# A change to a kernel

A Trainium2 kernel in Tile for eight cores. Each change is traced through the code before it is run; then its result is given, and at the end why.

## The inputs

From the reference program:

~~~python
kernel_name = 'mk_decoder_postln_d1_seqx_r8_1e65b5'
~~~

The reference program's inputs, by name, type and shape, before any split over the cores:

~~~text
x: bfloat16 [4, 512, 128]
ctx_1024: bfloat16 [4, 77, 128]
L0_attn_Wq: bfloat16 [128, 128]
L0_attn_bq: bfloat16 [128]
L0_attn_Wk: bfloat16 [128, 128]
L0_attn_bk: bfloat16 [128]
L0_attn_Wv: bfloat16 [128, 128]
L0_attn_bv: bfloat16 [128]
L0_attn_Wo: bfloat16 [128, 128]
L0_attn_bo: bfloat16 [128]
L0_attn_beta: bfloat16 [16]
L0_xattn_projection: bfloat16 [32, 128]
L0_ffn_gate_w: bfloat16 [128, 8]
L0_ffn_sh_gate: bfloat16 [128, 256]
L0_ffn_sh_up: bfloat16 [128, 256]
L0_ffn_sh_down: bfloat16 [256, 128]
L0_ffn_rt_gate: bfloat16 [8, 128, 256]
L0_ffn_rt_up: bfloat16 [8, 128, 256]
L0_ffn_rt_down: bfloat16 [8, 256, 128]
~~~

## The kernel

This version passes the check below.

~~~python
import math
from concourse import mybir
BF = mybir.dt.bfloat16
F32 = mybir.dt.float32
U32 = mybir.dt.uint32
AF = mybir.ActivationFunctionType
ALU = mybir.AluOpType
AX = mybir.AxisListType
def input_shard_spec():
    return {"x": (None, ("core_a", "core_b", "hbm"), None)}
def kernel(tc, ins, outs):
    nc = tc.nc
    out = outs[0]
    S, NB, D = 4, 64, 128
    EPS = 1e-5
    L = "L0_attn_"
    G = "L0_ffn_"
    from contextlib import ExitStack
    with ExitStack() as st:
        cst = st.enter_context(tc.sbuf_pool(name="cst", bufs=1))
        wk = st.enter_context(tc.sbuf_pool(name="wk", bufs=1))
        ps = st.enter_context(tc.psum_pool(name="ps", bufs=1))
        def sb(shape, dt, name):
            return cst.tile(shape, dt, name=name)
        xt = [sb([128, D], BF, f"xt{t}") for t in range(2)]
        xv = ins["x"].rearrange("s b d -> (s b) d")
        nc.sync.dma_start(out=xt[0][:], in_=xv[0:128, :])
        wraw = sb([128, 4, D], BF, "wraw")
        nc.scalar.dma_start(out=wraw[:, 0, :], in_=ins[L + "Wq"][:, :])
        nc.sync.dma_start(out=wraw[:, 1, :], in_=ins[L + "Wk"][:, :])
        nc.sync.dma_start(out=xt[1][:], in_=xv[128:256, :])
        nc.sync.dma_start(out=wraw[:, 2, :], in_=ins[L + "Wv"][:, :])
        nc.sync.dma_start(out=wraw[:, 3, :], in_=ins[L + "Wo"][:, :])
        par = sb([128, 5], BF, "par")
        def col(ap):
            return ap.rearrange("(p o) -> p o", o=1)
        beta = ins[L + "beta"]
        nc.gpsimd.dma_start(
            out=par[:, 0:1],
            in_=beta.rearrange("(h o) -> h o", o=1).unsqueeze(1).to_broadcast([16, 8, 1]),
        )
        for i, n in enumerate(("bq", "bk", "bv", "bo")):
            nc.gpsimd.dma_start(out=par[:, i + 1 : i + 2], in_=col(ins[L + n]))
        ctx = sb([77, S, D], BF, "ctx")
        nc.gpsimd.dma_start(out=ctx[:], in_=ins["ctx_1024"].rearrange("s l d -> l s d"))
        praw = sb([32, D], BF, "praw")
        nc.gpsimd.dma_start(out=praw[:], in_=ins["L0_xattn_projection"][:, :])
        gw = sb([128, 8], BF, "gw")
        nc.sync.dma_start(out=gw[:], in_=ins[G + "gate_w"][:, :])
        shg = sb([128, 2, 256], BF, "shg")
        nc.sync.dma_start(out=shg[:, 0, :], in_=ins[G + "sh_gate"][:, :])
        nc.sync.dma_start(out=shg[:, 1, :], in_=ins[G + "sh_up"][:, :])
        wg = sb([128, 8, 256], BF, "wg")
        wu = sb([128, 8, 256], BF, "wu")
        wd = sb([128, 9, 2, D], BF, "wd")
        nc.sync.dma_start(out=wg[:], in_=ins[G + "rt_gate"].rearrange("e h i -> h e i"))
        nc.sync.dma_start(out=wu[:], in_=ins[G + "rt_up"].rearrange("e h i -> h e i"))
        nc.sync.dma_start(
            out=wd[:, 8, :, :], in_=ins[G + "sh_down"].rearrange("(p c) h -> p c h", c=2)
        )
        nc.sync.dma_start(
            out=wd[:, 0:8, :, :],
            in_=ins[G + "rt_down"].rearrange("e (p c) h -> p e c h", c=2),
        )
        nc.scalar.preload_act_table_set("natural_log_exp_and_others")
        ident = sb([128, 128], BF, "ident")
        nc.gpsimd.memset(ident[:], 0.0)
        nc.gpsimd.affine_select(
            out=ident[:], in_=ident[:], pattern=[[-1, 128]], compare_op=ALU.not_equal,
            fill=1.0, base=0, channel_multiplier=1,
        )
        cen = sb([128, 128], BF, "cen")
        nc.vector.tensor_scalar(
            out=cen[:], in0=ident[:], scalar1=-1.0 / 128, scalar2=None, op0=ALU.add
        )
        blk = sb([128, 16, 8], BF, "blk")
        nc.gpsimd.memset(blk[:], 1.0)
        nc.gpsimd.affine_select(
            out=blk[:], in_=blk[:], pattern=[[-8, 16], [0, 8]], compare_op=ALU.is_ge,
            fill=0.0, base=0, channel_multiplier=1,
        )
        nc.gpsimd.affine_select(
            out=blk[:], in_=blk[:], pattern=[[8, 16], [0, 8]], compare_op=ALU.is_ge,
            fill=0.0, base=7, channel_multiplier=-1,
        )
        blkm = blk[:].rearrange("p a b -> p (a b)")
        smask = sb([128, 256], BF, "smask")
        nc.vector.memset(smask[:], -1e30)
        for s in range(S):
            nc.vector.memset(smask[32 * s : 32 * s + 32, 64 * s : 64 * s + 64], 0.0)
        epst = sb([128, 1], F32, "epst")
        nc.vector.memset(epst[:], EPS)
        kscale = 2.0 ** -18 / (1e-6 * math.sqrt(32.0))
        lnk = sb([128, 1], F32, "lnk")
        nc.vector.memset(lnk[:], math.log(kscale))
        ones1 = sb([1, 128], BF, "ones1")
        nc.vector.memset(ones1[:], 1.0)
        epsrow = sb([1, 129], BF, "epsrow")
        nc.vector.memset(epsrow[:, 0:128], 0.0)
        nc.vector.memset(epsrow[:, 128:129], 2.0 ** -18)
        iota8 = sb([128, 8], F32, "iota8")
        nc.gpsimd.iota(
            iota8[:], pattern=[[1, 8]], base=0, channel_multiplier=0,
            allow_small_or_imprecise_dtypes=True,
        )
        rfkp = sb([77, S, 128], BF, "rfkp")
        nc.vector.memset(rfkp[:], 0.0)
        parf = sb([128, 5], F32, "parf")
        nc.scalar.activation(out=parf[:, 0:1], in_=par[:, 0:1], func=AF.Exp, scale=-1.0)
        nc.vector.tensor_scalar(
            out=parf[:, 0:1], in0=parf[:, 0:1], scalar1=1.0 / math.sqrt(8.0), scalar2=None,
            op0=ALU.mult,
        )
        nc.vector.tensor_copy(parf[:, 1:5], par[:, 1:5])
        def psum(shape, dt, name, tag, bufs):
            return ps.tile(shape, dt, name=name, tag=tag, bufs=bufs)
        xT = sb([128, 256], BF, "xT")
        wT = sb([128, 4, 128], BF, "wT")
        px = psum([128, 256], BF, "px", "sm", 3)
        pw = psum([128, 3, 128], BF, "pw", "sm", 3)
        for t in range(2):
            nc.tensor.transpose(px[:, 128 * t : 128 * t + 128], xt[t][:], ident[:])
        nc.vector.tensor_copy(xT[:], px[:])
        for i in range(3):
            nc.tensor.transpose(pw[:, i, :], wraw[:, i, :], ident[:])
        nc.scalar.copy(wT[:, 0:3, :], pw[:])
        pwo = psum([128, 128], F32, "pwo", "sm", 3)
        nc.tensor.matmul(pwo[:], lhsT=wraw[:, 3, :], rhs=cen[:], start=True, stop=True)
        qT = sb([128, 4, NB], BF, "qT")
        kT = sb([128, 4, NB], BF, "kT")
        vT = sb([128, 4, NB], BF, "vT")
        pq = psum([128, 4, NB], F32, "pq", "sm", 3)
        nc.tensor.matmul(pq[:], lhsT=wT[:, 0, :], rhs=xT[:], start=True, stop=True)
        pk = psum([128, 4, NB], F32, "pk", "sm", 3)
        nc.tensor.matmul(pk[:], lhsT=wT[:, 1, :], rhs=xT[:], start=True, stop=True)
        nc.vector.tensor_scalar(
            out=qT[:], in0=pq[:], scalar1=parf[:, 1:2], scalar2=parf[:, 0:1],
            op0=ALU.add, op1=ALU.mult,
        )
        nc.scalar.activation(out=kT[:], in_=pk[:], func=AF.Identity, bias=parf[:, 2:3])
        pv_ = psum([128, 4, NB], F32, "pv", "sm", 3)
        nc.tensor.matmul(pv_[:], lhsT=wT[:, 2, :], rhs=xT[:], start=True, stop=True)
        nc.scalar.activation(out=vT[:], in_=pv_[:], func=AF.Identity, bias=parf[:, 3:4])
        nc.vector.tensor_copy(wT[:, 3, :], pwo[:])
        ctxT = sb([128, S, 77], BF, "ctxT")
        pct = psum([128, S, 78], BF, "pct", "sm", 3)
        for s in range(S):
            nc.tensor.transpose(pct[:, s, 0:77], ctx[:, s, :], ident[0:77, 0:77])
        nc.scalar.copy(ctxT[:], pct[:, :, 0:77])
        ppj = psum([128, 32], BF, "ppj", "sm", 3)
        nc.tensor.transpose(ppj[:], praw[:], ident[0:32, 0:32])
        pjT = sb([128, S, 32], BF, "pjT")
        nc.vector.tensor_copy(pjT[:], ppj[:].unsqueeze(1).to_broadcast([128, S, 32]))
        pj1 = pjT[:, 0, :]
        isd = 1.0 / math.sqrt(128.0)
        psc = psum([77, S, 32], F32, "psc", "sm", 3)
        pcc = psum([77, S, 128], F32, "pcc", "sm", 3)
        for s in range(S):
            nc.tensor.matmul(psc[:, s, :], lhsT=ctxT[:, s, :], rhs=pj1, start=True, stop=True)
        for s in range(S):
            nc.tensor.matmul(pcc[:, s, :], lhsT=ctxT[:, s, :], rhs=cen[:], start=True, stop=True)
        for s in range(S):
            nc.scalar.activation(
                out=rfkp[:, s, 32 * s : 32 * s + 32], in_=psc[:, s, :], func=AF.Exp,
                scale=isd, bias=lnk[0:77, :],
            )
        cc1 = sb([77, S, 129], BF, "cc1")
        nc.vector.memset(cc1[:, :, 128:129], 1.0)
        nc.scalar.copy(cc1[:, :, 0:128], pcc[:])
        pkv = psum([128, 129], F32, "pkv", "sm", 3)
        for s in range(S):
            nc.tensor.matmul(
                pkv[:], lhsT=rfkp[:, s, :], rhs=cc1[:, s, :], start=(s == 0), stop=(s == 3)
            )
        kvc = sb([128, 129], BF, "kvc")
        nc.vector.tensor_copy(kvc[:], pkv[:])
        aT = sb([128, 4, NB], BF, "aT")
        def attn(i):
            n = i + 1
            prod = wk.tile([128, n, NB], BF, name=f"prod{i}")
            nc.vector.tensor_tensor(
                out=prod[:], in0=qT[:, i : i + 1, :].to_broadcast([128, n, NB]),
                in1=kT[:, 0:n, :], op=ALU.mult,
            )
            sc = psum([128, n, NB], F32, f"sc{i}", "sm", 3)
            nc.tensor.matmul(sc[:], lhsT=blkm, rhs=prod[:], start=True, stop=True)
            nm = wk.tile([128, NB], BF, name=f"nm{i}")
            nc.vector.tensor_reduce(
                out=nm[:], in_=sc[:].rearrange("p j b -> p b j"), axis=AX.X, op=ALU.max,
                negate=True,
            )
            nc.tensor.matmul(
                sc[:], lhsT=ident[:], rhs=nm[:].unsqueeze(1).to_broadcast([128, n, NB]),
                start=False, stop=True, skip_group_check=True,
            )
            p = wk.tile([128, n, NB], BF, name=f"p{i}")
            nc.scalar.activation(out=p[:], in_=sc[:], func=AF.Exp)
            pv = wk.tile([128, n, NB], BF, name=f"pvv{i}")
            nc.vector.tensor_tensor(out=pv[:], in0=p[:], in1=vT[:, 0:n, :], op=ALU.mult)
            lo = psum([128, 2, NB], F32, f"lo{i}", "sm", 3)
            for j in range(n):
                nc.tensor.matmul(
                    lo[:, 0, :], lhsT=ident[:], rhs=p[:, j, :], start=(j == 0), stop=(j == n - 1)
                )
            for j in range(n):
                nc.tensor.matmul(
                    lo[:, 1, :], lhsT=ident[:], rhs=pv[:, j, :], start=(j == 0), stop=(j == n - 1)
                )
            r = wk.tile([128, NB], F32, name=f"r{i}")
            nc.vector.reciprocal(r[:], lo[:, 0, :])
            nc.vector.tensor_tensor(out=aT[:, i, :], in0=lo[:, 1, :], in1=r[:], op=ALU.mult)
        def rstd(v, name):
            lv = wk.tile([128, 1], F32, name="lv" + name)
            nc.scalar.activation(out=lv[:], in_=v, func=AF.Ln, bias=epst[:])
            r = wk.tile([128, 1], F32, name="rs" + name)
            nc.scalar.activation(out=r[:], in_=lv[:], func=AF.Exp, scale=-0.5)
            return r
        def front(t):
            c0 = 128 * t
            xp = psum([128, 128], F32, f"xp{t}", "sm", 3)
            nc.tensor.matmul(xp[:], lhsT=xT[:, c0 : c0 + 128], rhs=cen[:], start=True, stop=False)
            nc.tensor.matmul(
                xp[:], lhsT=par[:, 4:5].to_broadcast([128, 128]), rhs=cen[:], start=False, stop=False
            )
            nc.tensor.matmul(
                xp[:], lhsT=aT[:, 2 * t : 2 * t + 2, :].rearrange("p a b -> p (a b)"),
                rhs=wT[:, 3, :], start=False, stop=True,
            )
            junk = wk.tile([128, 128], BF, name=f"junk{t}")
            v1 = wk.tile([128, 1], F32, name=f"v1{t}")
            nc.scalar.activation(
                out=junk[:], in_=xp[:], func=AF.Square, scale=isd, accum_out=v1[:]
            )
            r1 = rstd(v1[:], f"a{t}")
            x1b = wk.tile([128, 128], BF, name=f"x1b{t}")
            nc.vector.tensor_scalar(
                out=x1b[:], in0=xp[:], scalar1=r1[:], scalar2=None, op0=ALU.mult
            )
            x1 = wk.tile([128, 128], F32, name=f"x1{t}")
            nc.vector.tensor_scalar(
                out=x1[:], in0=xp[:], scalar1=r1[:], scalar2=None, op0=ALU.mult
            )
            pt = psum([128, 128], BF, f"pt{t}", "sm", 3)
            nc.tensor.transpose(pt[:], x1b[:], ident[:])
            x1T = wk.tile([128, 128], BF, name=f"x1T{t}")
            nc.vector.tensor_copy(x1T[:], pt[:])
            prf = psum([128, 128], F32, f"prf{t}", "sm", 3)
            nc.tensor.matmul(prf[:], lhsT=ident[:], rhs=smask[:, c0 : c0 + 128], start=True, stop=False)
            nc.tensor.matmul(
                prf[:], lhsT=pjT[:].rearrange("p a b -> p (a b)"), rhs=x1T[:], start=False, stop=True
            )
            rfq = wk.tile([128, 128], BF, name=f"rfq{t}")
            nc.scalar.activation(out=rfq[:], in_=prf[:], func=AF.Exp, scale=isd)
            po = psum([128, 129], F32, f"po{t}", "sm", 3)
            nc.tensor.matmul(po[:], lhsT=ones1[:], rhs=epsrow[:], start=True, stop=False)
            nc.tensor.matmul(po[:], lhsT=rfq[:], rhs=kvc[:], start=False, stop=True)
            rn = wk.tile([128, 1], F32, name=f"rn{t}")
            nc.vector.reciprocal(rn[:], po[:, 128:129])
            xp2 = wk.tile([128, 128], F32, name=f"xp2{t}")
            nc.vector.scalar_tensor_tensor(
                out=xp2[:], in0=po[:, 0:128], scalar=rn[:], in1=x1[:], op0=ALU.mult, op1=ALU.add
            )
            return xp2
        def route(t, xp2):
            hl = wk.tile([128, 2, 128], BF, name=f"hl{t}")
            nc.scalar.copy(hl[:, 0, :], xp2[:])
            nc.vector.tensor_tensor(
                out=hl[:, 1, :], in0=xp2[:], in1=hl[:, 0, :], op=ALU.subtract
            )
            v2 = wk.tile([128, 1], F32, name=f"v2{t}")
            junk = wk.tile([128, 128], BF, name=f"junk2{t}")
            nc.scalar.activation(
                out=junk[:], in_=xp2[:], func=AF.Square, scale=isd, accum_out=v2[:]
            )
            r2 = rstd(v2[:], f"b{t}")
            ph = psum([128, 2, 128], BF, f"ph{t}", "sm", 3)
            for k in range(2):
                nc.tensor.transpose(ph[:, k, :], hl[:, k, :], ident[:])
            hlT = wk.tile([128, 2, 128], BF, name=f"hlT{t}")
            nc.vector.tensor_copy(hlT[:], ph[:])
            plg = psum([128, 8], F32, f"plg{t}", "sm", 3)
            for k in range(2):
                nc.tensor.matmul(plg[:], lhsT=hlT[:, k, :], rhs=gw[:], start=(k == 0), stop=(k == 1))
            mx = wk.tile([128, 8], F32, name=f"mx{t}")
            nc.vector.max(out=mx[:], in_=plg[:])
            ix = wk.tile([128, 8], U32, name=f"ix{t}")
            nc.vector.max_index(out=ix[:], in_max=mx[:], in_values=plg[:])
            ixf = wk.tile([128, 1], F32, name=f"ixf{t}")
            nc.vector.tensor_copy(ixf[:], ix[:, 0:1])
            oh = wk.tile([128, 8], BF, name=f"oh{t}")
            nc.vector.tensor_scalar(
                out=oh[:], in0=iota8[:], scalar1=ixf[:], scalar2=None, op0=ALU.is_equal
            )
            pm = psum([128, 8, 128], F32, f"pm{t}", "big", 1)
            for e in range(8):
                nc.tensor.matmul(
                    pm[:, e, :], lhsT=oh[:, e : e + 1].to_broadcast([128, 128]), rhs=ident[:],
                    start=True, stop=True,
                )
            mb = wk.tile([128, 8, 128], BF, name=f"mb{t}")
            nc.scalar.copy(mb[:, 0:4, :], pm[:, 0:4, :])
            nc.vector.tensor_copy(mb[:, 4:8, :], pm[:, 4:8, :])
            x2b = wk.tile([128, 128], BF, name=f"x2b{t}")
            nc.vector.tensor_scalar(
                out=x2b[:], in0=xp2[:], scalar1=r2[:], scalar2=None, op0=ALU.mult
            )
            zn = wk.tile([128, 1], F32, name=f"zn{t}")
            nc.vector.tensor_scalar(
                out=zn[:], in0=mx[:, 0:1], scalar1=r2[:], scalar2=-1.0, op0=ALU.mult, op1=ALU.mult
            )
            ez = wk.tile([128, 1], F32, name=f"ez{t}")
            nc.scalar.activation(out=ez[:], in_=zn[:], func=AF.Exp)
            den = wk.tile([128, 1], F32, name=f"den{t}")
            nc.vector.tensor_scalar(
                out=den[:], in0=ez[:], scalar1=1.0, scalar2=None, op0=ALU.add
            )
            scr = wk.tile([128, 1], F32, name=f"scr{t}")
            nc.vector.reciprocal(scr[:], den[:])
            xs = wk.tile([128, 128], BF, name=f"xs{t}")
            nc.vector.tensor_scalar(
                out=xs[:], in0=xp2[:], scalar1=r2[:], scalar2=scr[:], op0=ALU.mult, op1=ALU.mult
            )
            px2 = psum([128, 2, 128], BF, f"px2{t}", "sm", 3)
            nc.tensor.transpose(px2[:, 0, :], x2b[:], ident[:])
            nc.tensor.transpose(px2[:, 1, :], xs[:], ident[:])
            x2T = wk.tile([128, 2, 128], BF, name=f"x2T{t}")
            nc.vector.tensor_copy(x2T[:], px2[:])
            xm = wk.tile([128, 8, 128], BF, name=f"xm{t}")
            nc.vector.tensor_tensor(
                out=xm[:], in0=x2T[:, 1:2, :].to_broadcast([128, 8, 128]), in1=mb[:], op=ALU.mult
            )
            return x2T, mb, xm
        def swiglu(t, pgu, nm):
            sg = wk.tile([128, 2, 128], BF, name=f"sg{nm}{t}")
            nc.scalar.activation(out=sg[:], in_=pgu[:, 0, :, :], func=AF.Silu)
            a = wk.tile([128, 2, 128], BF, name=f"a{nm}{t}")
            nc.vector.tensor_tensor(out=a[:], in0=sg[:], in1=pgu[:, 1, :, :], op=ALU.mult)
            return a
        def ffn_up(t, x2T, mb, xm):
            psh = psum([128, 2, 2, 128], F32, f"psh{t}", "gu", 2)
            for k in range(2):
                for c in range(2):
                    nc.tensor.matmul(
                        psh[:, k, c, :], lhsT=shg[:, k, c::2], rhs=x2T[:, 0, :], start=True, stop=True
                    )
            ash = swiglu(t, psh, "s")
            pgu = psum([128, 2, 2, 128], F32, f"pgu{t}", "gu", 2)
            for k, w in enumerate((wg, wu)):
                for c in range(2):
                    for e in range(8):
                        nc.tensor.matmul(
                            pgu[:, k, c, :], lhsT=w[:, e, c::2], rhs=xm[:, e, :],
                            start=(e == 0), stop=(e == 7),
                        )
            art = swiglu(t, pgu, "r")
            am = wk.tile([128, 8, 2, 128], BF, name=f"am{t}")
            for h in range(2):
                nc.vector.tensor_tensor(
                    out=am[:, 4 * h : 4 * h + 4],
                    in0=art[:].unsqueeze(1).to_broadcast([128, 4, 2, 128]),
                    in1=mb[:, 4 * h : 4 * h + 4, :].unsqueeze(2).to_broadcast([128, 4, 2, 128]),
                    op=ALU.mult,
                )
            return ash, am
        mine = sb([128, 2, 128], BF, "mine")
        every = sb([128, 2, 8, 128], BF, "every")
        def ffn_down(t, x2T, ash, am):
            py = psum([128, 128], F32, f"py{t}", "y", 1)
            nc.tensor.matmul(py[:], lhsT=x2T[:, 0, :], rhs=ident[:], start=True, stop=False)
            for c in range(2):
                nc.tensor.matmul(py[:], lhsT=ash[:, c, :], rhs=wd[:, 8, c, :], start=False, stop=False)
            for e in range(8):
                for c in range(2):
                    nc.tensor.matmul(
                        py[:], lhsT=am[:, e, c, :], rhs=wd[:, e, c, :],
                        start=False, stop=(e == 7 and c == 1),
                    )
            bs = wk.tile([128, 6], F32, name=f"bs{t}")
            nc.vector.bn_stats(out=bs[:], in_=py[:])
            mv = wk.tile([128, 2], F32, name=f"mv{t}")
            nc.vector.bn_aggr(out=mv[:], in_=bs[:])
            r3 = rstd(mv[:, 1:2], f"c{t}")
            nc.vector.tensor_scalar(
                out=mine[:, t, :], in0=py[:], scalar1=mv[:, 0:1], scalar2=r3[:],
                op0=ALU.subtract, op1=ALU.mult,
            )
        attn(1)
        attn(2)
        nc.vector.tensor_copy(aT[:, 0, :], vT[:, 0, :])
        xpa = front(0)
        attn(3)
        ra = route(0, xpa)
        xpb = front(1)
        rb = route(1, xpb)
        nc.scalar.preload_act_table_set("silu_and_others")
        ua = ffn_up(0, *ra)
        ub = ffn_up(1, *rb)
        nc.scalar.preload_act_table_set("natural_log_exp_and_others")
        ffn_down(0, ra[0], *ua)
        ffn_down(1, rb[0], *ub)
        with tc.collective(replica_groups=[list(range(8))], shared_outs=[every[:]], sems=2) as cc:
            for t in range(2):
                cc.remote_dma_broadcast_einops(
                    every[:, t, :, :], mine[:, t, :], remote_sem=cc.sems[t], repeat="R p f -> S p R f"
                )
            for t in range(2):
                cc.wait_inc(cc.sems[t], 16, acquire=[every[:, t, :, :]])
        for t in range(2):
            for sl in range(2):
                nc.sync.dma_start(
                    out=out[2 * t + sl, :, :].rearrange("(r b) d -> b r d", r=8),
                    in_=every[64 * sl : 64 * sl + 64, t, :, :],
                )
~~~

## The check

Each version is built for the chip and then run in the instruction-level simulator with its race detector on. The run must end, and the outputs must be finite and agree with the reference within bounds. A version can fail by a data race, a semaphore race, a deadlock, NaN or inf, wrong values, a read of memory that it has not written, or a refusal by the build. The simulator fills memory that was never written with NaN and refuses most reads of bytes that still belong to an earlier tile. Tile gives a tile its slot at its first write; tiles of one tag take their slots in the order in which the code first writes them, while other ready work may be reordered; a deadlock over slots is found when the kernel is built.

## Change 1, to the kernel above

~~~diff
--- before.py
+++ after.py
@@ -20,33 +20,57 @@
         cst = st.enter_context(tc.sbuf_pool(name="cst", bufs=1))
         wk = st.enter_context(tc.sbuf_pool(name="wk", bufs=1))
         ps = st.enter_context(tc.psum_pool(name="ps", bufs=1))
+        ET = mybir.EngineType
+        st.enter_context(
+            tc.manual_schedule(engines={ET.PE, ET.DVE, ET.Activation, ET.Pool, ET.SP})
+        )
         def sb(shape, dt, name):
             return cst.tile(shape, dt, name=name)
-        xt = [sb([128, D], BF, f"xt{t}") for t in range(2)]
-        xv = ins["x"].rearrange("s b d -> (s b) d")
-        nc.sync.dma_start(out=xt[0][:], in_=xv[0:128, :])
+        xt = sb([128, 2, D], BF, "xt")
+        nc.sync.dma_start(
+            out=xt[:], in_=ins["x"].rearrange("s b d -> (s b) d").rearrange("(t p) d -> p t d", p=128)
+        )
         wraw = sb([128, 4, D], BF, "wraw")
         nc.scalar.dma_start(out=wraw[:, 0, :], in_=ins[L + "Wq"][:, :])
         nc.sync.dma_start(out=wraw[:, 1, :], in_=ins[L + "Wk"][:, :])
-        nc.sync.dma_start(out=xt[1][:], in_=xv[128:256, :])
-        nc.sync.dma_start(out=wraw[:, 2, :], in_=ins[L + "Wv"][:, :])
-        nc.sync.dma_start(out=wraw[:, 3, :], in_=ins[L + "Wo"][:, :])
         par = sb([128, 5], BF, "par")
         def col(ap):
             return ap.rearrange("(p o) -> p o", o=1)
+        nc.scalar.dma_start(out=par[:, 1:2], in_=col(ins[L + "bq"]))
+        nc.sync.dma_start(out=par[:, 2:3], in_=col(ins[L + "bk"]))
+        nc.sync.dma_start(out=wraw[:, 2, :], in_=ins[L + "Wv"][:, :])
+        nc.sync.dma_start(out=wraw[:, 3, :], in_=ins[L + "Wo"][:, :])
+        ctx = sb([77, S, 129], BF, "ctx")
+        nc.sync.dma_start(out=ctx[:, :, 0:128], in_=ins["ctx_1024"].rearrange("s l d -> l s d"))
+        nc.scalar.preload_act_table_set("natural_log_exp_and_others")
+        ident = sb([128, 128], BF, "ident")
+        nc.vector.memset(ident[:], 0.0)
+        nc.gpsimd.affine_select(
+            out=ident[:], in_=ident[:], pattern=[[-1, 128]], compare_op=ALU.not_equal,
+            fill=1.0, base=0, channel_multiplier=1,
+        )
         beta = ins[L + "beta"]
         nc.gpsimd.dma_start(
             out=par[:, 0:1],
             in_=beta.rearrange("(h o) -> h o", o=1).unsqueeze(1).to_broadcast([16, 8, 1]),
         )
-        for i, n in enumerate(("bq", "bk", "bv", "bo")):
-            nc.gpsimd.dma_start(out=par[:, i + 1 : i + 2], in_=col(ins[L + n]))
-        ctx = sb([77, S, D], BF, "ctx")
-        nc.gpsimd.dma_start(out=ctx[:], in_=ins["ctx_1024"].rearrange("s l d -> l s d"))
+        blk = sb([128, 16, 8], BF, "blk")
+        nc.vector.memset(blk[:], 1.0)
+        nc.gpsimd.affine_select(
+            out=blk[:], in_=blk[:], pattern=[[-8, 16], [0, 8]], compare_op=ALU.is_ge,
+            fill=0.0, base=0, channel_multiplier=1,
+        )
+        nc.gpsimd.affine_select(
+            out=blk[:], in_=blk[:], pattern=[[8, 16], [0, 8]], compare_op=ALU.is_ge,
+            fill=0.0, base=7, channel_multiplier=-1,
+        )
+        blkm = blk[:].rearrange("p a b -> p (a b)")
+        nc.gpsimd.dma_start(out=par[:, 3:4], in_=col(ins[L + "bv"]))
+        nc.gpsimd.dma_start(out=par[:, 4:5], in_=col(ins[L + "bo"]))
         praw = sb([32, D], BF, "praw")
         nc.gpsimd.dma_start(out=praw[:], in_=ins["L0_xattn_projection"][:, :])
         gw = sb([128, 8], BF, "gw")
-        nc.sync.dma_start(out=gw[:], in_=ins[G + "gate_w"][:, :])
+        nc.gpsimd.dma_start(out=gw[:], in_=ins[G + "gate_w"][:, :])
         shg = sb([128, 2, 256], BF, "shg")
         nc.sync.dma_start(out=shg[:, 0, :], in_=ins[G + "sh_gate"][:, :])
         nc.sync.dma_start(out=shg[:, 1, :], in_=ins[G + "sh_up"][:, :])
@@ -62,28 +86,8 @@
             out=wd[:, 0:8, :, :],
             in_=ins[G + "rt_down"].rearrange("e (p c) h -> p e c h", c=2),
         )
-        nc.scalar.preload_act_table_set("natural_log_exp_and_others")
-        ident = sb([128, 128], BF, "ident")
-        nc.gpsimd.memset(ident[:], 0.0)
-        nc.gpsimd.affine_select(
-            out=ident[:], in_=ident[:], pattern=[[-1, 128]], compare_op=ALU.not_equal,
-            fill=1.0, base=0, channel_multiplier=1,
-        )
-        cen = sb([128, 128], BF, "cen")
-        nc.vector.tensor_scalar(
-            out=cen[:], in0=ident[:], scalar1=-1.0 / 128, scalar2=None, op0=ALU.add
-        )
-        blk = sb([128, 16, 8], BF, "blk")
-        nc.gpsimd.memset(blk[:], 1.0)
-        nc.gpsimd.affine_select(
-            out=blk[:], in_=blk[:], pattern=[[-8, 16], [0, 8]], compare_op=ALU.is_ge,
-            fill=0.0, base=0, channel_multiplier=1,
-        )
-        nc.gpsimd.affine_select(
-            out=blk[:], in_=blk[:], pattern=[[8, 16], [0, 8]], compare_op=ALU.is_ge,
-            fill=0.0, base=7, channel_multiplier=-1,
-        )
-        blkm = blk[:].rearrange("p a b -> p (a b)")
+        iota8 = sb([128, 8], U32, "iota8")
+        nc.gpsimd.iota(iota8[:], pattern=[[1, 8]], base=0, channel_multiplier=0)
         smask = sb([128, 256], BF, "smask")
         nc.vector.memset(smask[:], -1e30)
         for s in range(S):
@@ -98,83 +102,58 @@
         epsrow = sb([1, 129], BF, "epsrow")
         nc.vector.memset(epsrow[:, 0:128], 0.0)
         nc.vector.memset(epsrow[:, 128:129], 2.0 ** -18)
-        iota8 = sb([128, 8], F32, "iota8")
-        nc.gpsimd.iota(
-            iota8[:], pattern=[[1, 8]], base=0, channel_multiplier=0,
-            allow_small_or_imprecise_dtypes=True,
-        )
-        rfkp = sb([77, S, 128], BF, "rfkp")
+        rfkp = sb([77, S, 160], BF, "rfkp")
         nc.vector.memset(rfkp[:], 0.0)
+        nc.vector.memset(ctx[:, :, 128:129], 1.0)
+        cen = sb([128, 128], BF, "cen")
+        nc.vector.tensor_scalar(
+            out=cen[:], in0=ident[:], scalar1=-1.0 / 128, scalar2=None, op0=ALU.add
+        )
+        identf = sb([128, 128], F32, "identf")
+        nc.vector.tensor_copy(identf[:], ident[:])
+        isd = 1.0 / math.sqrt(128.0)
+        def psum(shape, dt, name, tag, bufs):
+            return ps.tile(shape, dt, name=name, tag=tag, bufs=bufs)
+        def sm(shape, dt, name):
+            return psum(shape, dt, name, "sm", 4)
+        def gu(shape, dt, name):
+            return psum(shape, dt, name, "gu", 3)
+        xT = sb([128, 256], BF, "xT")
+        wT = sb([128, 4, 128], BF, "wT")
+        px = sm([128, 256], BF, "px")
+        pw = sm([128, 2, 128], BF, "pw")
+        pw2 = sm([128, 128], BF, "pw2")
+        pwo = psum([128, 128], F32, "pwo", "y", 1)
+        for t in range(2):
+            nc.tensor.transpose(px[:, 128 * t : 128 * t + 128], xt[:, t, :], ident[:])
+        nc.vector.tensor_copy(xT[:], px[:])
+        for i in range(2):
+            nc.tensor.transpose(pw[:, i, :], wraw[:, i, :], ident[:])
+        nc.scalar.copy(wT[:, 0:2, :], pw[:])
         parf = sb([128, 5], F32, "parf")
         nc.scalar.activation(out=parf[:, 0:1], in_=par[:, 0:1], func=AF.Exp, scale=-1.0)
         nc.vector.tensor_scalar(
             out=parf[:, 0:1], in0=parf[:, 0:1], scalar1=1.0 / math.sqrt(8.0), scalar2=None,
             op0=ALU.mult,
         )
-        nc.vector.tensor_copy(parf[:, 1:5], par[:, 1:5])
-        def psum(shape, dt, name, tag, bufs):
-            return ps.tile(shape, dt, name=name, tag=tag, bufs=bufs)
-        xT = sb([128, 256], BF, "xT")
-        wT = sb([128, 4, 128], BF, "wT")
-        px = psum([128, 256], BF, "px", "sm", 3)
-        pw = psum([128, 3, 128], BF, "pw", "sm", 3)
-        for t in range(2):
-            nc.tensor.transpose(px[:, 128 * t : 128 * t + 128], xt[t][:], ident[:])
-        nc.vector.tensor_copy(xT[:], px[:])
-        for i in range(3):
-            nc.tensor.transpose(pw[:, i, :], wraw[:, i, :], ident[:])
-        nc.scalar.copy(wT[:, 0:3, :], pw[:])
-        pwo = psum([128, 128], F32, "pwo", "sm", 3)
-        nc.tensor.matmul(pwo[:], lhsT=wraw[:, 3, :], rhs=cen[:], start=True, stop=True)
+        nc.vector.tensor_copy(parf[:, 1:3], par[:, 1:3])
         qT = sb([128, 4, NB], BF, "qT")
         kT = sb([128, 4, NB], BF, "kT")
         vT = sb([128, 4, NB], BF, "vT")
-        pq = psum([128, 4, NB], F32, "pq", "sm", 3)
-        nc.tensor.matmul(pq[:], lhsT=wT[:, 0, :], rhs=xT[:], start=True, stop=True)
-        pk = psum([128, 4, NB], F32, "pk", "sm", 3)
+        pq = sm([128, 3, NB], F32, "pq")
+        nc.tensor.matmul(pq[:], lhsT=wT[:, 0, :], rhs=xT[:, 64:256], start=True, stop=True)
+        pk = sm([128, 4, NB], F32, "pk")
         nc.tensor.matmul(pk[:], lhsT=wT[:, 1, :], rhs=xT[:], start=True, stop=True)
+        nc.tensor.transpose(pw2[:], wraw[:, 2, :], ident[:])
+        nc.tensor.matmul(pwo[:], lhsT=wraw[:, 3, :], rhs=cen[:], start=True, stop=True)
         nc.vector.tensor_scalar(
-            out=qT[:], in0=pq[:], scalar1=parf[:, 1:2], scalar2=parf[:, 0:1],
+            out=qT[:, 1:4, :], in0=pq[:], scalar1=parf[:, 1:2], scalar2=parf[:, 0:1],
             op0=ALU.add, op1=ALU.mult,
         )
         nc.scalar.activation(out=kT[:], in_=pk[:], func=AF.Identity, bias=parf[:, 2:3])
-        pv_ = psum([128, 4, NB], F32, "pv", "sm", 3)
-        nc.tensor.matmul(pv_[:], lhsT=wT[:, 2, :], rhs=xT[:], start=True, stop=True)
-        nc.scalar.activation(out=vT[:], in_=pv_[:], func=AF.Identity, bias=parf[:, 3:4])
-        nc.vector.tensor_copy(wT[:, 3, :], pwo[:])
-        ctxT = sb([128, S, 77], BF, "ctxT")
-        pct = psum([128, S, 78], BF, "pct", "sm", 3)
-        for s in range(S):
-            nc.tensor.transpose(pct[:, s, 0:77], ctx[:, s, :], ident[0:77, 0:77])
-        nc.scalar.copy(ctxT[:], pct[:, :, 0:77])
-        ppj = psum([128, 32], BF, "ppj", "sm", 3)
-        nc.tensor.transpose(ppj[:], praw[:], ident[0:32, 0:32])
-        pjT = sb([128, S, 32], BF, "pjT")
-        nc.vector.tensor_copy(pjT[:], ppj[:].unsqueeze(1).to_broadcast([128, S, 32]))
-        pj1 = pjT[:, 0, :]
-        isd = 1.0 / math.sqrt(128.0)
-        psc = psum([77, S, 32], F32, "psc", "sm", 3)
-        pcc = psum([77, S, 128], F32, "pcc", "sm", 3)
-        for s in range(S):
-            nc.tensor.matmul(psc[:, s, :], lhsT=ctxT[:, s, :], rhs=pj1, start=True, stop=True)
-        for s in range(S):
-            nc.tensor.matmul(pcc[:, s, :], lhsT=ctxT[:, s, :], rhs=cen[:], start=True, stop=True)
-        for s in range(S):
-            nc.scalar.activation(
-                out=rfkp[:, s, 32 * s : 32 * s + 32], in_=psc[:, s, :], func=AF.Exp,
-                scale=isd, bias=lnk[0:77, :],
-            )
-        cc1 = sb([77, S, 129], BF, "cc1")
-        nc.vector.memset(cc1[:, :, 128:129], 1.0)
-        nc.scalar.copy(cc1[:, :, 0:128], pcc[:])
-        pkv = psum([128, 129], F32, "pkv", "sm", 3)
-        for s in range(S):
-            nc.tensor.matmul(
-                pkv[:], lhsT=rfkp[:, s, :], rhs=cc1[:, s, :], start=(s == 0), stop=(s == 3)
-            )
-        kvc = sb([128, 129], BF, "kvc")
-        nc.vector.tensor_copy(kvc[:], pkv[:])
+        nc.scalar.copy(wT[:, 2, :], pw2[:])
         aT = sb([128, 4, NB], BF, "aT")
+        pv_ = sm([128, 4, NB], F32, "pv")
         def attn(i):
             n = i + 1
             prod = wk.tile([128, n, NB], BF, name=f"prod{i}")
@@ -182,8 +161,9 @@
                 out=prod[:], in0=qT[:, i : i + 1, :].to_broadcast([128, n, NB]),
                 in1=kT[:, 0:n, :], op=ALU.mult,
             )
-            sc = psum([128, n, NB], F32, f"sc{i}", "sm", 3)
+            sc = sm([128, n, NB], F32, f"sc{i}")
             nc.tensor.matmul(sc[:], lhsT=blkm, rhs=prod[:], start=True, stop=True)
+            yield
             nm = wk.tile([128, NB], BF, name=f"nm{i}")
             nc.vector.tensor_reduce(
                 out=nm[:], in_=sc[:].rearrange("p j b -> p b j"), axis=AX.X, op=ALU.max,
@@ -195,29 +175,37 @@
             )
             p = wk.tile([128, n, NB], BF, name=f"p{i}")
             nc.scalar.activation(out=p[:], in_=sc[:], func=AF.Exp)
+            yield
             pv = wk.tile([128, n, NB], BF, name=f"pvv{i}")
             nc.vector.tensor_tensor(out=pv[:], in0=p[:], in1=vT[:, 0:n, :], op=ALU.mult)
-            lo = psum([128, 2, NB], F32, f"lo{i}", "sm", 3)
+            l = gu([128, NB], F32, f"l{i}")
             for j in range(n):
                 nc.tensor.matmul(
-                    lo[:, 0, :], lhsT=ident[:], rhs=p[:, j, :], start=(j == 0), stop=(j == n - 1)
+                    l[:], lhsT=ident[:], rhs=p[:, j, :], start=(j == 0), stop=(j == n - 1)
                 )
+            o = gu([128, NB], F32, f"o{i}")
             for j in range(n):
                 nc.tensor.matmul(
-                    lo[:, 1, :], lhsT=ident[:], rhs=pv[:, j, :], start=(j == 0), stop=(j == n - 1)
+                    o[:], lhsT=ident[:], rhs=pv[:, j, :], start=(j == 0), stop=(j == n - 1)
                 )
+            ll = wk.tile([128, NB], F32, name=f"ll{i}")
+            nc.scalar.activation(out=ll[:], in_=l[:], func=AF.Ln)
             r = wk.tile([128, NB], F32, name=f"r{i}")
-            nc.vector.reciprocal(r[:], lo[:, 0, :])
-            nc.vector.tensor_tensor(out=aT[:, i, :], in0=lo[:, 1, :], in1=r[:], op=ALU.mult)
+            nc.scalar.activation(out=r[:], in_=ll[:], func=AF.Exp, scale=-1.0)
+            yield
+            nc.vector.tensor_tensor(out=aT[:, i, :], in0=o[:], in1=r[:], op=ALU.mult)
+            yield
         def rstd(v, name):
             lv = wk.tile([128, 1], F32, name="lv" + name)
             nc.scalar.activation(out=lv[:], in_=v, func=AF.Ln, bias=epst[:])
             r = wk.tile([128, 1], F32, name="rs" + name)
             nc.scalar.activation(out=r[:], in_=lv[:], func=AF.Exp, scale=-0.5)
             return r
-        def front(t):
+        mine = sb([128, 2, 128], BF, "mine")
+        every = sb([128, 2, 8, 128], BF, "every")
+        def half(t):
             c0 = 128 * t
-            xp = psum([128, 128], F32, f"xp{t}", "sm", 3)
+            xp = psum([128, 128], F32, f"xp{t}", "sm", 4)
             nc.tensor.matmul(xp[:], lhsT=xT[:, c0 : c0 + 128], rhs=cen[:], start=True, stop=False)
             nc.tensor.matmul(
                 xp[:], lhsT=par[:, 4:5].to_broadcast([128, 128]), rhs=cen[:], start=False, stop=False
@@ -232,84 +220,85 @@
                 out=junk[:], in_=xp[:], func=AF.Square, scale=isd, accum_out=v1[:]
             )
             r1 = rstd(v1[:], f"a{t}")
+            yield
             x1b = wk.tile([128, 128], BF, name=f"x1b{t}")
             nc.vector.tensor_scalar(
                 out=x1b[:], in0=xp[:], scalar1=r1[:], scalar2=None, op0=ALU.mult
             )
+            pt = sm([128, 128], BF, f"pt{t}")
+            nc.tensor.transpose(pt[:], x1b[:], ident[:])
             x1 = wk.tile([128, 128], F32, name=f"x1{t}")
             nc.vector.tensor_scalar(
                 out=x1[:], in0=xp[:], scalar1=r1[:], scalar2=None, op0=ALU.mult
             )
-            pt = psum([128, 128], BF, f"pt{t}", "sm", 3)
-            nc.tensor.transpose(pt[:], x1b[:], ident[:])
+            yield
             x1T = wk.tile([128, 128], BF, name=f"x1T{t}")
-            nc.vector.tensor_copy(x1T[:], pt[:])
-            prf = psum([128, 128], F32, f"prf{t}", "sm", 3)
+            nc.scalar.copy(x1T[:], pt[:])
+            prf = sm([128, 128], F32, f"prf{t}")
             nc.tensor.matmul(prf[:], lhsT=ident[:], rhs=smask[:, c0 : c0 + 128], start=True, stop=False)
             nc.tensor.matmul(
                 prf[:], lhsT=pjT[:].rearrange("p a b -> p (a b)"), rhs=x1T[:], start=False, stop=True
             )
+            yield
             rfq = wk.tile([128, 128], BF, name=f"rfq{t}")
             nc.scalar.activation(out=rfq[:], in_=prf[:], func=AF.Exp, scale=isd)
-            po = psum([128, 129], F32, f"po{t}", "sm", 3)
+            po = sm([128, 129], F32, f"po{t}")
             nc.tensor.matmul(po[:], lhsT=ones1[:], rhs=epsrow[:], start=True, stop=False)
             nc.tensor.matmul(po[:], lhsT=rfq[:], rhs=kvc[:], start=False, stop=True)
+            yield
             rn = wk.tile([128, 1], F32, name=f"rn{t}")
             nc.vector.reciprocal(rn[:], po[:, 128:129])
             xp2 = wk.tile([128, 128], F32, name=f"xp2{t}")
             nc.vector.scalar_tensor_tensor(
                 out=xp2[:], in0=po[:, 0:128], scalar=rn[:], in1=x1[:], op0=ALU.mult, op1=ALU.add
             )
-            return xp2
-        def route(t, xp2):
-            hl = wk.tile([128, 2, 128], BF, name=f"hl{t}")
-            nc.scalar.copy(hl[:, 0, :], xp2[:])
+            yield
+            ph = sm([128, 128], F32, f"ph{t}")
+            nc.tensor.transpose(ph[:], xp2[:], identf[:])
+            v2 = wk.tile([128, 1], F32, name=f"v2{t}")
+            junk2 = wk.tile([128, 128], BF, name=f"junk2{t}")
+            nc.scalar.activation(
+                out=junk2[:], in_=xp2[:], func=AF.Square, scale=isd, accum_out=v2[:]
+            )
+            yield
+            hlT = wk.tile([128, 2, 128], BF, name=f"hlT{t}")
+            nc.scalar.copy(hlT[:, 0, :], ph[:])
+            r2 = rstd(v2[:], f"b{t}")
             nc.vector.tensor_tensor(
-                out=hl[:, 1, :], in0=xp2[:], in1=hl[:, 0, :], op=ALU.subtract
-            )
-            v2 = wk.tile([128, 1], F32, name=f"v2{t}")
-            junk = wk.tile([128, 128], BF, name=f"junk2{t}")
-            nc.scalar.activation(
-                out=junk[:], in_=xp2[:], func=AF.Square, scale=isd, accum_out=v2[:]
-            )
-            r2 = rstd(v2[:], f"b{t}")
-            ph = psum([128, 2, 128], BF, f"ph{t}", "sm", 3)
-            for k in range(2):
-                nc.tensor.transpose(ph[:, k, :], hl[:, k, :], ident[:])
-            hlT = wk.tile([128, 2, 128], BF, name=f"hlT{t}")
-            nc.vector.tensor_copy(hlT[:], ph[:])
-            plg = psum([128, 8], F32, f"plg{t}", "sm", 3)
+                out=hlT[:, 1, :], in0=ph[:], in1=hlT[:, 0, :], op=ALU.subtract
+            )
+            plg = sm([128, 8], F32, f"plg{t}")
             for k in range(2):
                 nc.tensor.matmul(plg[:], lhsT=hlT[:, k, :], rhs=gw[:], start=(k == 0), stop=(k == 1))
+            yield
+            x2b = wk.tile([128, 128], BF, name=f"x2b{t}")
+            nc.vector.tensor_scalar(
+                out=x2b[:], in0=xp2[:], scalar1=r2[:], scalar2=None, op0=ALU.mult
+            )
+            px2 = sm([128, 2, 128], BF, f"px2{t}")
+            nc.tensor.transpose(px2[:, 0, :], x2b[:], ident[:])
             mx = wk.tile([128, 8], F32, name=f"mx{t}")
             nc.vector.max(out=mx[:], in_=plg[:])
+            yield
             ix = wk.tile([128, 8], U32, name=f"ix{t}")
             nc.vector.max_index(out=ix[:], in_max=mx[:], in_values=plg[:])
-            ixf = wk.tile([128, 1], F32, name=f"ixf{t}")
-            nc.vector.tensor_copy(ixf[:], ix[:, 0:1])
+            zn = wk.tile([128, 1], F32, name=f"zn{t}")
+            nc.vector.tensor_scalar(
+                out=zn[:], in0=mx[:, 0:1], scalar1=r2[:], scalar2=-1.0, op0=ALU.mult, op1=ALU.mult
+            )
             oh = wk.tile([128, 8], BF, name=f"oh{t}")
             nc.vector.tensor_scalar(
-                out=oh[:], in0=iota8[:], scalar1=ixf[:], scalar2=None, op0=ALU.is_equal
-            )
-            pm = psum([128, 8, 128], F32, f"pm{t}", "big", 1)
+                out=oh[:], in0=iota8[:], scalar1=ix[:, 0:1], scalar2=None, op0=ALU.is_equal
+            )
+            ez = wk.tile([128, 1], F32, name=f"ez{t}")
+            nc.scalar.activation(out=ez[:], in_=zn[:], func=AF.Exp)
+            pm = [gu([128, 4, 128], F32, f"pm{t}{h}") for h in range(2)]
             for e in range(8):
                 nc.tensor.matmul(
-                    pm[:, e, :], lhsT=oh[:, e : e + 1].to_broadcast([128, 128]), rhs=ident[:],
-                    start=True, stop=True,
+                    pm[e // 4][:, e % 4, :], lhsT=oh[:, e : e + 1].to_broadcast([128, 128]),
+                    rhs=ident[:], start=True, stop=True,
                 )
-            mb = wk.tile([128, 8, 128], BF, name=f"mb{t}")
-            nc.scalar.copy(mb[:, 0:4, :], pm[:, 0:4, :])
-            nc.vector.tensor_copy(mb[:, 4:8, :], pm[:, 4:8, :])
-            x2b = wk.tile([128, 128], BF, name=f"x2b{t}")
-            nc.vector.tensor_scalar(
-                out=x2b[:], in0=xp2[:], scalar1=r2[:], scalar2=None, op0=ALU.mult
-            )
-            zn = wk.tile([128, 1], F32, name=f"zn{t}")
-            nc.vector.tensor_scalar(
-                out=zn[:], in0=mx[:, 0:1], scalar1=r2[:], scalar2=-1.0, op0=ALU.mult, op1=ALU.mult
-            )
-            ez = wk.tile([128, 1], F32, name=f"ez{t}")
-            nc.scalar.activation(out=ez[:], in_=zn[:], func=AF.Exp)
+            yield
             den = wk.tile([128, 1], F32, name=f"den{t}")
             nc.vector.tensor_scalar(
                 out=den[:], in0=ez[:], scalar1=1.0, scalar2=None, op0=ALU.add
@@ -320,61 +309,64 @@
             nc.vector.tensor_scalar(
                 out=xs[:], in0=xp2[:], scalar1=r2[:], scalar2=scr[:], op0=ALU.mult, op1=ALU.mult
             )
-            px2 = psum([128, 2, 128], BF, f"px2{t}", "sm", 3)
-            nc.tensor.transpose(px2[:, 0, :], x2b[:], ident[:])
             nc.tensor.transpose(px2[:, 1, :], xs[:], ident[:])
+            yield
             x2T = wk.tile([128, 2, 128], BF, name=f"x2T{t}")
             nc.vector.tensor_copy(x2T[:], px2[:])
+            mb = wk.tile([128, 8, 128], BF, name=f"mb{t}")
             xm = wk.tile([128, 8, 128], BF, name=f"xm{t}")
-            nc.vector.tensor_tensor(
-                out=xm[:], in0=x2T[:, 1:2, :].to_broadcast([128, 8, 128]), in1=mb[:], op=ALU.mult
-            )
-            return x2T, mb, xm
-        def swiglu(t, pgu, nm):
-            sg = wk.tile([128, 2, 128], BF, name=f"sg{nm}{t}")
-            nc.scalar.activation(out=sg[:], in_=pgu[:, 0, :, :], func=AF.Silu)
-            a = wk.tile([128, 2, 128], BF, name=f"a{nm}{t}")
-            nc.vector.tensor_tensor(out=a[:], in0=sg[:], in1=pgu[:, 1, :, :], op=ALU.mult)
-            return a
-        def ffn_up(t, x2T, mb, xm):
-            psh = psum([128, 2, 2, 128], F32, f"psh{t}", "gu", 2)
+            xsb = x2T[:, 1:2, :].to_broadcast([128, 4, 128])
+            nc.scalar.copy(mb[:, 4:8, :], pm[1][:])
+            nc.vector.tensor_tensor(out=xm[:, 0:4, :], in0=xsb, in1=pm[0][:], op=ALU.mult)
+            nc.vector.tensor_tensor(out=xm[:, 4:8, :], in0=xsb, in1=mb[:, 4:8, :], op=ALU.mult)
+            nc.scalar.copy(mb[:, 0:4, :], pm[0][:])
+            yield
+            psh = gu([128, 2, 2, 128], F32, f"psh{t}")
             for k in range(2):
                 for c in range(2):
                     nc.tensor.matmul(
                         psh[:, k, c, :], lhsT=shg[:, k, c::2], rhs=x2T[:, 0, :], start=True, stop=True
                     )
-            ash = swiglu(t, psh, "s")
-            pgu = psum([128, 2, 2, 128], F32, f"pgu{t}", "gu", 2)
-            for k, w in enumerate((wg, wu)):
-                for c in range(2):
+            pgu = []
+            for c in range(2):
+                pg = gu([128, 2, 128], F32, f"pgu{t}{c}")
+                for k, w in enumerate((wg, wu)):
                     for e in range(8):
                         nc.tensor.matmul(
-                            pgu[:, k, c, :], lhsT=w[:, e, c::2], rhs=xm[:, e, :],
+                            pg[:, k, :], lhsT=w[:, e, c::2], rhs=xm[:, e, :],
                             start=(e == 0), stop=(e == 7),
                         )
-            art = swiglu(t, pgu, "r")
-            am = wk.tile([128, 8, 2, 128], BF, name=f"am{t}")
-            for h in range(2):
-                nc.vector.tensor_tensor(
-                    out=am[:, 4 * h : 4 * h + 4],
-                    in0=art[:].unsqueeze(1).to_broadcast([128, 4, 2, 128]),
-                    in1=mb[:, 4 * h : 4 * h + 4, :].unsqueeze(2).to_broadcast([128, 4, 2, 128]),
-                    op=ALU.mult,
-                )
-            return ash, am
-        mine = sb([128, 2, 128], BF, "mine")
-        every = sb([128, 2, 8, 128], BF, "every")
-        def ffn_down(t, x2T, ash, am):
+                pgu.append(pg)
+            yield
+            sgs = wk.tile([128, 2, 128], BF, name=f"sgs{t}")
+            nc.scalar.activation(out=sgs[:], in_=psh[:, 0, :, :], func=AF.Silu)
+            ash = wk.tile([128, 2, 128], BF, name=f"ash{t}")
+            nc.vector.tensor_tensor(out=ash[:], in0=sgs[:], in1=psh[:, 1, :, :], op=ALU.mult)
+            am = []
+            for c in range(2):
+                sg = wk.tile([128, 128], BF, name=f"sg{t}{c}")
+                nc.scalar.activation(out=sg[:], in_=pgu[c][:, 0, :], func=AF.Silu)
+                ar = wk.tile([128, 1, 128], BF, name=f"ar{t}{c}")
+                nc.vector.tensor_tensor(out=ar[:, 0, :], in0=sg[:], in1=pgu[c][:, 1, :], op=ALU.mult)
+                amc = wk.tile([128, 8, 128], BF, name=f"am{t}{c}")
+                for h in range(2):
+                    nc.vector.tensor_tensor(
+                        out=amc[:, 4 * h : 4 * h + 4, :], in0=ar[:].to_broadcast([128, 4, 128]),
+                        in1=mb[:, 4 * h : 4 * h + 4, :], op=ALU.mult,
+                    )
+                am.append(amc)
+            yield
             py = psum([128, 128], F32, f"py{t}", "y", 1)
             nc.tensor.matmul(py[:], lhsT=x2T[:, 0, :], rhs=ident[:], start=True, stop=False)
             for c in range(2):
                 nc.tensor.matmul(py[:], lhsT=ash[:, c, :], rhs=wd[:, 8, c, :], start=False, stop=False)
-            for e in range(8):
-                for c in range(2):
+            for c in range(2):
+                for e in range(8):
                     nc.tensor.matmul(
-                        py[:], lhsT=am[:, e, c, :], rhs=wd[:, e, c, :],
+                        py[:], lhsT=am[c][:, e, :], rhs=wd[:, e, c, :],
                         start=False, stop=(e == 7 and c == 1),
                     )
+            yield
             bs = wk.tile([128, 6], F32, name=f"bs{t}")
             nc.vector.bn_stats(out=bs[:], in_=py[:])
             mv = wk.tile([128, 2], F32, name=f"mv{t}")
@@ -384,20 +376,64 @@
                 out=mine[:, t, :], in0=py[:], scalar1=mv[:, 0:1], scalar2=r3[:],
                 op0=ALU.subtract, op1=ALU.mult,
             )
-        attn(1)
-        attn(2)
+            yield
+        def go(g, n=1):
+            for _ in range(n):
+                next(g)
+        a1, a2, a3 = attn(1), attn(2), attn(3)
+        go(a1), go(a2), go(a3)
+        nc.tensor.matmul(pv_[:], lhsT=wT[:, 2, :], rhs=xT[:], start=True, stop=True)
+        nc.vector.tensor_copy(parf[:, 3:4], par[:, 3:4])
+        go(a1)
+        nc.scalar.activation(out=vT[:], in_=pv_[:], func=AF.Identity, bias=parf[:, 3:4])
+        go(a2), go(a3)
         nc.vector.tensor_copy(aT[:, 0, :], vT[:, 0, :])
-        xpa = front(0)
-        attn(3)
-        ra = route(0, xpa)
-        xpb = front(1)
-        rb = route(1, xpb)
+        nc.vector.tensor_copy(wT[:, 3, :], pwo[:])
+        go(a1), go(a1), go(a2)
+        ctxT = sb([128, S, 77], BF, "ctxT")
+        pct = gu([128, S, 78], BF, "pct")
+        for s in range(S):
+            nc.tensor.transpose(pct[:, s, 0:77], ctx[:, s, 0:128], ident[0:77, 0:77])
+        ppj = gu([128, 32], BF, "ppj")
+        nc.tensor.transpose(ppj[:], praw[:], ident[0:32, 0:32])
+        pjT = sb([128, S, 32], BF, "pjT")
+        go(a3), go(a2), go(a3)
+        A, B = half(0), half(1)
+        go(A)
+        nc.scalar.copy(ctxT[:], pct[:, :, 0:77])
+        nc.vector.tensor_copy(pjT[:], ppj[:].unsqueeze(1).to_broadcast([128, S, 32]))
+        go(B)
+        psc = gu([77, S, 32], F32, "psc")
+        for s in range(S):
+            nc.tensor.matmul(psc[:, s, :], lhsT=ctxT[:, s, :], rhs=pjT[:, 0, :], start=True, stop=True)
+        nc.scalar.activation(
+            out=rfkp[:, :, 0:32], in_=psc[:], func=AF.Exp, scale=isd, bias=lnk[0:77, :]
+        )
+        rfkf = rfkp[:].rearrange("p a b -> p (a b)")
+        go(A)
+        pkv = gu([128, 129], F32, "pkv")
+        for s in range(S):
+            nc.tensor.matmul(
+                pkv[:], lhsT=rfkf[:, 128 * s : 128 * s + 128], rhs=ctx[:, s, :],
+                start=(s == 0), stop=(s == 3),
+            )
+        kvm = wk.tile([128, 1], F32, name="kvm")
+        nc.vector.tensor_reduce(out=kvm[:], in_=pkv[:, 0:128], axis=AX.X, op=ALU.add)
+        nc.vector.tensor_scalar(
+            out=kvm[:], in0=kvm[:], scalar1=1.0 / 128, scalar2=None, op0=ALU.mult
+        )
+        kvc = sb([128, 129], BF, "kvc")
+        nc.vector.tensor_scalar(
+            out=kvc[:, 0:128], in0=pkv[:, 0:128], scalar1=kvm[:], scalar2=None, op0=ALU.subtract
+        )
+        nc.vector.tensor_copy(kvc[:, 128:129], pkv[:, 128:129])
+        for _ in range(10):
+            go(B), go(A)
         nc.scalar.preload_act_table_set("silu_and_others")
-        ua = ffn_up(0, *ra)
-        ub = ffn_up(1, *rb)
+        go(A)
+        go(B), go(B)
         nc.scalar.preload_act_table_set("natural_log_exp_and_others")
-        ffn_down(0, ra[0], *ua)
-        ffn_down(1, rb[0], *ub)
+        go(A), go(B), go(A), go(B)
         with tc.collective(replica_groups=[list(range(8))], shared_outs=[every[:]], sems=2) as cc:
             for t in range(2):
                 cc.remote_dma_broadcast_einops(
~~~

### Trace

**Step 1. The diff in order.**
- `tc.manual_schedule(engines={PE, DVE, Activation, Pool, SP})` is entered after the pools.
- `xt` becomes one tile [128, 2, 128]. `par` loads are split over queues. `ctx` becomes [77, 4, 129].
- `ident` and `blk` are memset on DVE. `iota8` becomes U32. `rfkp` becomes [77, 4, 160]. `identf` is new.
- PSUM tags become `sm` 4, `gu` 3, `y` 1. `pwo` moves to `y`.
- `pq` covers three positions. `attn` becomes a generator, with `l` and `o` in `gu` and the reciprocal as Ln then Exp.
- `front`, `route` and the FFN become the generator `half`. `ph` is an fp32 transpose, `pm` two tiles, `pgu` two tiles.
- K/V centring moves to `kvm`. The driver interleaves `a1`, `a2`, `a3`, `A`, `B`.

**Step 2. PSUM space.** `pm` halves are 4·128·4 = 2048 bytes, `psh` is 2·2·128·4 = 2048, `pq` is 768, `po` and `pkv` 516. Each tile is one bank, and 4 + 3 + 1 = 8 banks fill PSUM exactly.

**Step 3. Generator counts.** `attn` yields 4 times. `a1` is advanced 1+1+2, `a2` 1+1+1+1, `a3` 1+1+1+1. `half` yields 15 times: A gets 1+1+10+1+1+1 = 15, B gets 1+10+2+1+1 = 15. Every body runs up to its last yield, and `mine[:, t, :]` is written for both t.

**Step 4. `rfkp` at pitch 160.** The Exp writes block s at flat 160s..160s+31. The matmul reads 128s..128s+127. For s=0 the block is at offset 0; s=1, 160 in 128..255, offset 32; s=3, 480..511 in 384..511, offset 96. No block enters another window, and the rest is zeroed by `nc.vector.memset(rfkp[:], 0.0)`. The block diagonal is preserved.

**Step 5. Unwritten bytes?** `qT[:, 0]` is no longer written; `attn` reads `qT[:, i : i + 1, :]` for i = 1..3 only. `pq` uses `xT[:, 64:256]`, 192 columns for 3·64. `parf[:, 4]` is unwritten and unread; `bo` is read from `par[:, 4:5]`. `parf[:, 3:4]` is copied before the `vT` activation. `ctx[:, :, 128:129]` is memset and the DMA fills the rest. `aT[:, 0]` and `wT[:, 3]` are written before `go(A)`. `pct` column 77 stays unread.

**Step 6. Values.** Centring is linear over features, so subtracting `kvm` from the first 128 columns of `pkv` equals summing centred contexts; column 128 is the plain sum. `exp(-ln l)` acts on l at least about 1. `hlT[:, 0]` is bf16 of the transposed `xp2` and `hlT[:, 1]` the remainder, as before.

**Step 7. Operands.** `ph` is F32 with F32 input and `identf`, matching the TensorE rule that a transpose writes its input dtype. `xm[:, 0:4]` has one PSUM input, as do the `hlT` subtraction and the gated products. `is_equal` takes a U32 pointer scalar with U32 `iota8`. The Trainium skill's DVE scalar-operand page says a pointer scalar is read at its own dtype and converted to fp32, so 0..7 compare exactly. No Pool instruction touches PSUM.

**Step 8. `sm` slots.** `px` and `pw` are read before `pw2` is first written as fifth tile. `pv_` is created early but takes its slot at its matmul, after `sc1`, `sc2`, `sc3`: four live, with `pq`, `pk`, `pw2` already read. All four are read before `xp0`. In the loop trip k runs B step k+1 and A step k+2. Trip 1: `pt0`, `xp1`, `pt1` are three. Trip 6: `plg0`, `plg1`, `px2_0`. Trip 7: `px2_1` makes four, then A9 reads `plg0` last. Trip 10 needs none. The tag never needs a fifth.

**Step 9. `gu` at `l3`.** `a2` step 3 leaves `o2` live, then `pct` and `ppj` are written. `go(a3)` first writes `l3` before `go(a2)` reads `o2`. Three are live, so does this lock? DVE's next work is `pvv3`, needing `p3` and `vT`, then the product that reads `o2`, needing `r2` from an ACT instruction queued ahead of `ll3`. Neither needs `l3`. So PE waits, `o2` is released, `l3` proceeds. `o3` then needs `l3` released: ACT's next instruction is the Ln of `l3`, which does not need `o3`. If order is kept per engine there is no cycle. A single global order would stop here; the body of `manual_schedule` is not printed, though its argument is a set of engines.

**Step 10. `gu` at `pm`.** `psc` and `pkv` are read before the loop. Trip 7 (A9) writes `pm00`, `pm01`. Trip 8 (B9) writes `pm10` in the third slot, and `pm11` has none. PE stops at e=4 of B, ahead of A10's `nc.tensor.transpose(px2[:, 1, :], xs[:], ident[:])`. `pm00` is read by the first `xm` product, which needs `x2T0`, which needs that blocked transpose: `pm00` cannot be what frees the slot. `pm01` has one reader, `nc.scalar.copy(mb[:, 4:8, :], pm[1][:])`. Ahead of it on ACT is `ez1`, needing `zn1` on DVE, which needs `mx1` and `r2`, neither behind `pm11`. So `pm01` is released and `pm11` takes it. This holds for slots drawn from a free pool; a strict rotation of three would hand `pm11` the slot of `pm00` and lock. Slots here come from a free pool, so the cycle does not close.

**Step 11. `gu` in the FFN and `y`.** Trip 10: B11 reads `pm10` and `pm11`, its inputs lying ahead of A12 on PE; A12 fills three slots. A13 reads all three before B12. B13 follows. For `y`, `py1` (B14) is written before A15 reads `py0`; A15's DVE and ACT work depends on `py0` only, so PE waits and continues. `pwo` was released by the `wT[:, 3, :]` copy.

**Step 12. Accumulation bits.** `sc` is extended with `start=False` after one full matmul in its own bank, so bits are set on all its columns. `pgu` runs its k=0 group to the end before k=1 clears the bank. `l` and `o` have separate banks. The second `px2` transpose adds to nothing. No open group is cleared.

**Step 13. Tables and queues.** The silu preload comes after all Exp work of both halves up to step 12; Silu runs in A13 and B13; the Ln/Exp set returns before A15. Pool waits on DVE memsets that wait on nothing. The final DMAs still follow `cc.wait_inc`.

**Step 14. Forecast.** No wrong value, unwritten read or illegal operand was found. The riskiest new access is the first write of `pm11`, closed by `nc.scalar.copy(mb[:, 4:8, :], pm[1][:])` as the sole reader of `pm01`. The remaining risk is a slot deadlock at `l3` or `pm11` if the builder orders more strictly than per engine, then a refusal of the U32 comparison. A pass is expected.

Verdict before the run: it passes the check (chance of passing: 77 in 100).

### Result

The version passed the check.

## Why change 1 passed

A near version deadlocked:

~~~text
concourse.bass_interp.DeadlockException: Deadlock detected!
Tile pv_197 (needed by I-212, InstMatmult from kernel.py::385) is waiting for a slot of tag 'sm' of pool 'ps' (bufs=4); all of that tag's slots are held by pwo_173, sc1_202, sc2_206, sc3_210.
If the tiles on a line above must be live at the same time, raise bufs= for their tag or give some of them another tag.
Core 0, ins I-216, InstMatmult from kernel.py::172 deadlocked waiting for instruction I-212, InstMatmult from kernel.py::385 to start in instruction I-216
Core 0, ins I-218, InstActivation from kernel.py::177 deadlocked waiting for instruction I-216, InstMatmult from kernel.py::172 to complete in instruction I-218
[cut]
~~~

From that version to this one:

~~~diff
--- before.py
+++ after.py
@@ -124,5 +124,5 @@
         pw = sm([128, 2, 128], BF, "pw")
         pw2 = sm([128, 128], BF, "pw2")
-        pwo = sm([128, 128], F32, "pwo")
+        pwo = psum([128, 128], F32, "pwo", "y", 1)
         for t in range(2):
             nc.tensor.transpose(px[:, 128 * t : 128 * t + 128], xt[:, t, :], ident[:])
~~~

The place that decides it is tag `sm` at `pv_`. When PE reaches `nc.tensor.matmul(pv_[:], ...)`, `sc1`, `sc2` and `sc3` are already written and still needed. Each gets its `nm` added by a second matmul and is then read by the Exp that makes `p`, and both come later. With `pv_` that makes four tiles for four slots.

The line that keeps it right is `pwo = psum([128, 128], F32, "pwo", "y", 1)`. `pwo` stays live until `nc.vector.tensor_copy(wT[:, 3, :], pwo[:])`, which the driver issues after the `pv_` matmul. The next `y` tile is `py0`, far later.

The near version had `pwo = sm(...)`, and its message names the holders: `pwo_173, sc1_202, sc2_206, sc3_210`. I-212, the `pv_` matmul, finds no slot. I-216, likely the `nm` matmul of `sc1`, stands behind it on PE, and I-218, likely the Exp, waits for I-216, so no `sc` slot is freed. By the code, `pwo` cannot be freed either: on DVE its copy follows `aT[:, 0, :]` from `vT`, which needs `pv_`.

The deciding rule comes from the message and the code: a tile keeps its slot until its last reader, and the fifth live tile of a four-slot tag waits, here on work queued behind it.

The trace in hindsight. Step 8 decided it: it places the first write of `pv_` at its matmul, after `sc1`, `sc2` and `sc3`, and counts four live tiles. It does not say that this holds only because `pwo` left `sm`; step 1 records the move and step 11 the release by the `wT[:, 3, :]` copy. Its other peak also recounts: `plg0`, `plg1`, `px2_0` and `px2_1` are four in trip 7.

Steps 9 and 14 left open whether `manual_schedule`, whose body is not printed, orders more strictly than per engine. The pass settles that `l3` and `pm11` get their slots, and that the U32 comparison of step 7 is accepted by the build. It settles nothing about the chip.

To carry over. When an interleaved driver keeps several tiles of one PSUM tag open at once, list every tile of that tag whose last reader is still to come at each first write, including early ones such as `pwo` that are read late. Then check that whatever frees a slot is not queued behind the instruction that needs it.
